# A change to a kernel

A Trainium2 kernel in Tile. Each change is traced through the code before it is run; then its result is given, and at the end why.

## The inputs

The reference program's inputs, by name, type and shape:

~~~text
x: float32 [4, 32, 128, 128]
L0_conv_norm1_w: float32 [1]
L0_conv_norm1_b: float32 [1]
L0_conv_Kcw: float32 [1, 32, 32, 17, 2]
L0_conv_Ksw: float32 [32, 1]
L0_conv_Qcw: float32 [1, 32, 32, 17, 2]
L0_conv_Qsw: float32 [32, 1]
L0_conv_Vcw: float32 [1, 32, 32, 17, 2]
L0_conv_Vsw: float32 [32, 1]
L0_conv_Pcw: float32 [32, 1, 64, 33, 2]
L0_conv_Psw: float32 [1, 32]
L0_conv_attn_w: float32 [1]
L0_conv_attn_b: float32 [1]
L0_conv_norm2_w: float32 [1]
L0_conv_norm2_b: float32 [1]
L0_conv_m0cw: float32 [1, 1, 64, 33, 2]
L0_conv_m0sw: float32 [1, 1]
L0_conv_m1cw: float32 [1, 1, 64, 33, 2]
L0_conv_m1sw: float32 [1, 1]
L0_conv_mon_w: float32 [1]
L0_conv_mon_b: float32 [1]
L1_attn_W1: float32 [256, 16]
L1_attn_b1: float32 [16]
L1_attn_w2: float32 [16, 1]
L1_attn_b2: float32 [1]
L1_ffn_router_w: float32 [128, 8]
L1_ffn_router_b: float32 [8]
L1_ffn_expert_w: float32 [8, 128, 128]
L1_ffn_expert_b: float32 [8, 128]
~~~

## The kernel

This version passes the check below. Parts that the changes do not touch are left out, as marked.

~~~python
import numpy as np
import concourse.bass as bass
import concourse.tile as tile
from concourse import mybir
from concourse.masks import make_identity
F32 = mybir.dt.float32
AF = mybir.ActivationFunctionType
ALU = mybir.AluOpType
AX = mybir.AxisListType
PSUM = bass.MemoryType.PSUM
P = 128
B, T, H, C = 4, 32, 128, 128
NH = 32
KX, KY = 64, 33
KA = 17
GI = 8
NPIX = H * C
A = 16
GROUP_SIZES = (6, 5, 5)
DSCALE = 128.0
NE = 8
IC = 1024
NB = IC // P
QC = 512
QB = QC // P
(N1W, N1B, AW, AB, N2W, N2B, MW, MB, S0, S1, B2) = range(11)
B1, W2, RB = 11, 27, 43
NSMALL = 51
def _constants():
    w = np.arange(P)
    kx = np.concatenate([np.arange(32), np.arange(-32, 0)])
    ky = np.arange(KY)
    th = 2 * np.pi / P
    c, s = np.cos(th * np.outer(w, kx)), np.sin(th * np.outer(w, kx))
    rows = np.concatenate([c, -s, s, c, -c, s], 1)
    inv_rows = np.concatenate(
        [np.concatenate([c.T, -s.T], 0), np.concatenate([s.T, c.T], 0)], 1
    )
    angle = th * np.outer(w, ky)
    cols = np.concatenate([np.cos(angle), -np.sin(angle)], 1) / NPIX
    twice = np.where(ky == 0, 1.0, 2.0)[:, None]
    inv_cols = np.concatenate([twice * np.cos(angle.T), -twice * np.sin(angle.T)], 0)
    p = np.arange(P)
    same = (p[:, None] % 32 == np.arange(32)[None, :]).astype(np.float64)
    block = (p[:, None] // 32 == np.arange(4)[None, :]).astype(np.float64)
    by_p = np.concatenate([rows, inv_rows, cols, same, block], 1)
    return by_p.astype(np.float32), inv_cols.astype(np.float32)
NCONST = 384 + 256 + 2 * KY + 32 + 4
def _signs():
    groups = []
    a = 0
    for m in GROUP_SIZES:
        s = np.zeros((A + 1, 2**m), np.float32)
        for n in range(2**m):
            for i in range(m):
                s[a + i, n] = -1.0 if n >> i & 1 else 1.0
# ... lines 57 to 63 stand in the diff
    nc.vector.tensor_scalar(ve, var, eps, None, ALU.add)
    nc.gpsimd.tensor_tensor(out, ve, nhalf.to_broadcast([P, n]), ALU.pow)
def layer0(tc, x, kcw, qcw, vcw, pcw, m0cw, m1cw, heads, small_row, by_p, inv_cols, x1):
    nc = tc.nc
    pools = [tc.tile_pool(name="l0_const", bufs=1), tc.tile_pool(name="l0_ps", bufs=2, space=PSUM)]
    const, ps = (p.__enter__() for p in pools)
    cst = const.tile([P, NCONST], F32, name="cst")
    nc.sync.dma_start(out=cst, in_=by_p)
    icol = const.tile([2 * KY, P], F32, name="icol")
    nc.sync.dma_start(out=icol, in_=inv_cols)
    row_1, row_i, row_m = (cst[:, i : i + 128] for i in (0, 128, 256))
    inv_re, inv_im = cst[:, 384:512], cst[:, 512:640]
    cols = cst[:, 640 : 640 + 2 * KY]
    same = cst[:, 640 + 2 * KY : 672 + 2 * KY]
    block = cst[:, 672 + 2 * KY : 676 + 2 * KY]
    par = const.tile([P, NSMALL], F32, name="par")
    nc.sync.dma_start(out=par, in_=small_row.partition_broadcast(P))
    ident = const.tile([P, P], F32, name="ident")
    make_identity(nc, ident)
    mean_w = const.tile([P, P], F32, name="mean_w")
    nc.vector.memset(mean_w, 1.0 / NPIX)
    nhalf = const.tile([P, 1], F32, name="nhalf")
    nc.vector.memset(nhalf, -0.5)
    mcw = []
    for name, src in (("m0cw", m0cw), ("m1cw", m1cw)):
        t = const.tile([P, KY, 2], F32, name=f"{name}_t")
        for half in range(2):
            nc.scalar.dma_start(out=t[half * KX : (half + 1) * KX], in_=src)
        mcw.append(t)
    w_re = const.tile([P, KA, NH], F32, name="w_re")
    w_im = const.tile([P, KA, NH], F32, name="w_im")
    qk = const.tile([NH, NH], F32, name="qk")
    g_re = const.tile([P, 9, P], F32, name="g_re")
    g_im = const.tile([P, 9, P], F32, name="g_im")
    hs = const.tile([NH, 4], F32, name="hs")
    nc.scalar.dma_start(out=hs, in_=heads)
    ks, qs, vs, psw = (hs[:, i : i + 1] for i in range(4))
    pv = const.tile([NH, 1], F32, name="pv")
    nc.vector.tensor_mul(pv, psw, vs)
    with tc.tile_pool(name="l0_prep", bufs=1) as prep:
        def padded(src, name):
            raw = prep.tile([NH, 32, KA, 2], F32, name=f"{name}_raw")
            nc.sync.dma_start(out=raw, in_=src)
            out = []
            for ri in range(2):
                t = prep.tile([NH, KX, KA], F32, name=f"{name}_{ri}")
# ... lines 110 to 114 left out
                op = ALU.add if ri == 0 else ALU.subtract
                nc.vector.tensor_tensor(t[:, 1:, 0], c0[:, 1:], c0[:, :0:-1], op)
                nc.vector.tensor_scalar(t[:, 1:, 0], t[:, 1:, 0], 0.5, None, ALU.mult)
                if ri == 1:
                    nc.vector.memset(t[:, 0:1, 0], 0.0)
                out.append(t)
# ... lines 121 to 124 left out
        nc.vector.tensor_scalar(k_re, k_re, ks, None, ALU.add)
        nc.vector.tensor_scalar(q_re, q_re, qs, None, ALU.add)
# ... lines 127 to 129 left out
        for part, (a, b, c, d, op) in enumerate(
            (
                (q_re, k_re, q_im, k_im, ALU.add),
                (q_im, k_re, q_re, k_im, ALU.subtract),
            )
        ):
# ... lines 136 to 138 left out
            for half in range(2):
                view = wd[:, :, half, :].rearrange("n y x -> n x y")
                nc.vector.tensor_scalar(view, t1, 128.0, None, ALU.mult)
            nc.vector.tensor_scalar(wd[:, 0], wd[:, 0], 0.5, None, ALU.mult)
            dst = (w_re, w_im)[part]
            for y0 in range(0, KA, 16):
                n = min(16, KA - y0)
                pt = ps.tile([P, 16, NH], F32, name="pt", tag="a")
                for y in range(n):
                    nc.tensor.transpose(
                        pt[:, y, :],
                        wd[:, y0 + y].rearrange("n h x -> n (h x)"),
                        ident[:NH, :NH],
                    )
                nc.vector.tensor_copy(dst[:, y0 : y0 + n], pt[:, :n])
        nc.vector.memset(w_re[96:97, 0], 0.0)
        qk1 = prep.tile([NH, 1], F32, name="qk1")
        nc.vector.tensor_scalar(qk1, qs, ks, 128.0, ALU.mult, ALU.mult)
        qkd = prep.tile([NH, NH], F32, name="qkd")
        nc.vector.tensor_scalar(qkd, ident[:NH, :NH], qk1, None, ALU.mult)
        ones_n = prep.tile([NH, NH], F32, name="ones_n")
        nc.vector.memset(ones_n, 1.0)
        pq = ps.tile([NH, NH], F32, name="pq", tag="a")
        nc.tensor.matmul(pq, ones_n, qkd, start=True, stop=True)
        nc.vector.tensor_copy(qk, pq)
        pw = prep.tile([NH, KX, KY, 2], F32, name="pw")
        nc.sync.dma_start(out=pw, in_=pcw)
        p1 = prep.tile([NH, KX, KA], F32, name="p1")
        nc.vector.tensor_scalar(p1, pw[:, :, :KA, 0], psw, None, ALU.add)
        gd = prep.tile([NH, KY, P], F32, name="gd")
        for ri, (b, d, op) in enumerate(
            ((v_re, v_im, ALU.subtract), (v_im, v_re, ALU.add))
        ):
            g = gd[:, :, :KX].rearrange("n y x -> n x y")
            nc.vector.tensor_scalar(g, pw[:, :, :, ri], vs, None, ALU.mult)
            nc.vector.tensor_mul(t1, p1, b)
            nc.vector.tensor_mul(t2, pw[:, :, :KA, 1], d)
            nc.vector.tensor_tensor(t1, t1, t2, op)
            nc.vector.tensor_tensor(g[:, :, :KA], g[:, :, :KA], t1, ALU.add)
            nc.vector.tensor_copy(gd[:, :, KX:], gd[:, :, :KX])
            dst = (g_re, g_im)[ri]
            for q in range(4):
                n = len(range(q, KY, 4))
                nc.sync.dma_start(
                    out=dst[32 * q : 32 * q + 32, :n, :], in_=gd[:, q::4, :]
                )
    work = [
        tc.tile_pool(name="l0_big", bufs=2),
        tc.tile_pool(name="l0_grp", bufs=2),
        tc.tile_pool(name="l0_small", bufs=4),
    ]
    big, grp, small = (p.__enter__() for p in work)
    pools += work
# ... lines 192 to 198 left out
    def image_means(src):
        n = src.shape[1]
        s = small.tile([P, n], F32, name="s", tag=f"s{n}")
        nc.vector.tensor_reduce(s, src, AX.X, ALU.add)
        m = ps.tile([P, n], F32, name="m", tag="stat")
        nc.tensor.matmul(m, mean_w, s, start=True, stop=True)
        return m
    def inorm(src, out, w=None, b=None):
        n = src.shape[1]
        full = [P, n, C]
        m = image_means(src)
        nc.vector.tensor_tensor(out, src, m.unsqueeze(2).to_broadcast(full), ALU.subtract)
        sq = grp.tile(full, F32, name="sq", tag="sq", bufs=2)
        nc.scalar.activation(sq, out, AF.Square)
        v = image_means(sq)
        r = small.tile([P, n], F32, name="r", tag="r")
        _inv_std(nc, small, r, v, 1e-5, nhalf)
        if w is not None:
            nc.vector.tensor_scalar(r, r, w, None, ALU.mult)
        nc.vector.tensor_mul(out, out, r.unsqueeze(2).to_broadcast(full))
        if b is not None:
            nc.scalar.activation(out, out, AF.Identity, bias=b)
    def transform(images, mirrored=None):
        z = grp.tile([P, 2, GI, KY], F32, name="z", tag="z", bufs=4)
        for k in range(0, GI, 4):
            pi = ps.tile([P, 4, P], F32, name="pi", tag="a")
            for j in range(4):
                nc.tensor.transpose(pi[:, j], images[k + j], ident)
            it = grp.tile([P, 4, P], F32, name="it", tag="z", bufs=4)
            evacuate(it, pi)
            pz = ps.tile([P, 4, 2, KY], F32, name="pz", tag="b")
            for j in range(4):
                nc.tensor.matmul(pz[:, j], it[:, j], cols, start=True, stop=True)
            evacuate(z[:, :, k : k + 4], pz.rearrange("w t r y -> w r t y"))
        px = ps.tile([P, GI, KY], F32, name="px", tag="a")
        nc.tensor.matmul(px, row_1, z[:, 0], start=True, stop=False)
        nc.tensor.matmul(px, row_i, z[:, 1], start=False, stop=True)
        pxi = ps.tile([P, GI, KY], F32, name="pxi", tag="b")
        nc.tensor.matmul(pxi, row_i, z[:, 0], start=True, stop=False)
        nc.tensor.matmul(pxi, row_m, z[:, 1], start=False, stop=True)
        if mirrored is not None:
            pm = ps.tile([P, GI], F32, name="pm", tag="stat")
            nc.tensor.matmul(pm, row_1, z[:, 0, :, KY - 1], start=True, stop=True)
            nc.vector.tensor_copy(mirrored, pm)
        return px, pxi
    def inverse(spec, take):
        v = grp.tile([P, GI, 2, KY], F32, name="v", tag="z", bufs=4)
        for ri, rows in enumerate((inv_re, inv_im)):
            pv2 = ps.tile([P, GI, KY], F32, name="pv2", tag="ab"[ri])
            nc.tensor.matmul(pv2, rows, spec, start=True, stop=True)
            evacuate(v[:, :, ri], pv2)
        for k in range(0, GI, 4):
            pt = ps.tile([2 * KY, 4, P], F32, name="pt", tag="a")
            for j in range(4):
                nc.tensor.transpose(pt[:, j], v[:, k + j].rearrange("w r y -> w (r y)"), ident)
            vt = grp.tile([2 * KY, 4, P], F32, name="vt", tag="z", bufs=4)
            evacuate(vt, pt)
            four = ps.tile([P, 4, C], F32, name="four", tag="b")
# ... lines 257 to 259 left out
    for b in range(B):
        xt = big.tile([P, T, C], F32, name=f"x_{b}", tag="x")
# ... lines 262 to 265 left out
        def group_mean(parts):
            tot = small.tile([P, 32], F32, name="tot", tag="tot")
            nc.vector.tensor_reduce(tot, parts.rearrange("p k g -> p g k"), AX.X, ALU.add)
            m = ps.tile([P, 32], F32, name="gm", tag="stat")
            nc.tensor.matmul(m, mean_w, tot, start=True, stop=True)
# ... lines 271 to 273 left out
        def over(t):
            return t.unsqueeze(2).unsqueeze(1).to_broadcast([P, GI, 32, 4])
        parts = small.tile([P, T // GI, 32], F32, name="parts", tag="parts")
        for k in range(T // GI):
            sl = xt[:, k * GI : (k + 1) * GI]
            nc.vector.tensor_reduce(
                parts[:, k], sl.rearrange("p h (g f) -> p g h f", f=4), AX.XY, ALU.add
            )
        gm = group_mean(parts)
        parts = small.tile([P, T // GI, 32], F32, name="parts", tag="parts")
        for k in range(T // GI):
            sl = slice(k * GI, (k + 1) * GI)
            nc.vector.tensor_tensor(grouped(y[:, sl]), grouped(xt[:, sl]), over(gm), ALU.subtract)
            sq = grp.tile([P, GI, C], F32, name="sq", tag="sq", bufs=2)
            nc.scalar.activation(sq, y[:, sl], AF.Square)
            nc.vector.tensor_reduce(
                parts[:, k], sq.rearrange("p h (g f) -> p g h f", f=4), AX.XY, ALU.add
            )
        gv = group_mean(parts)
        gr = small.tile([P, 32], F32, name="gr", tag="gr")
        _inv_std(nc, small, gr, gv, 1e-5, nhalf)
        xn = big.tile([P, C, T], F32, name=f"xn_{b}", tag="xn", bufs=1)
# ... lines 296 to 298 left out
        for g in range(0, T, GI):
            yg = y[:, g : g + GI]
            nc.vector.tensor_tensor(grouped(yg), grouped(yg), over(gr), ALU.mult)
            inorm(
                yg,
                xn[:, :, g : g + GI].rearrange("w c t -> w t c"),
                par[:, N1W : N1W + 1],
                par[:, N1B : N1B + 1],
            )
            i = slice(g, g + GI)
            px, pxi = transform([xn[:, :, g + t] for t in range(GI)], xs[:, i])
            nc.scalar.copy(xf[:, :, i], px.rearrange("p t y -> p y t"))
# ... lines 311 to 314 left out
        so = ps.tile([T, T], F32, name="so", tag="stat")
        xh = small.tile([P, T], F32, name="xh", tag="xh")
        nc.vector.tensor_scalar(xh, xs, 0.5, None, ALU.mult)
# ... lines 318 to 321 left out
        nc.vector.tensor_tensor(
            sod,
            ident[:T, :T].unsqueeze(2).to_broadcast([T, T, T]),
            so.unsqueeze(1).to_broadcast([T, T, T]),
            ALU.mult,
        )
        sc = ps.tile([NH, T, T], F32, name="sc", tag="sc", bufs=1)
        for yy in range(KA):
            xs_b = xf[:, yy].unsqueeze(1).to_broadcast(tt)
            pa = grp.tile(tt, F32, name="pa", tag="pr", bufs=3)
            nc.vector.tensor_tensor(pa, xf[:, yy].unsqueeze(2).to_broadcast(tt), xs_b, ALU.mult)
            pb = grp.tile(tt, F32, name="pb", tag="pr", bufs=3)
            nc.gpsimd.tensor_tensor(pb, xi[:, yy].unsqueeze(2).to_broadcast(tt), xs_b, ALU.mult)
            for wt, pp in ((w_re, pa), (w_im, pb)):
                for h in range(2):
                    th = slice(16 * h, 16 * h + 16)
                    nc.tensor.matmul(
                        sc[:, th],
                        wt[:, yy],
                        pp[:, th],
                        start=yy == 0 and wt is w_re,
                        stop=False,
                    )
        for h in range(2):
            th = slice(16 * h, 16 * h + 16)
# ... lines 347 to 350 left out
        mx = small.tile([NH, T], F32, name="mx", tag="mx")
        nc.vector.tensor_reduce(mx, sc, AX.X, ALU.max)
        nc.vector.tensor_tensor(ph, sc, mx.unsqueeze(2).to_broadcast(nn), ALU.subtract)
        nc.scalar.activation(ph, ph, AF.Exp)
        sm = small.tile([NH, T], F32, name="sm", tag="mx")
        nc.vector.tensor_reduce(sm, ph, AX.X, ALU.add)
        nc.vector.reciprocal(sm, sm)
        nc.vector.tensor_tensor(ph, ph, sm.unsqueeze(2).to_broadcast(nn), ALU.mult)
# ... lines 359 to 361 left out
        cp = small.tile([P, T], F32, name="cp", tag="cp")
        for h in range(2):
            th = slice(16 * h, 16 * h + 16)
            cm = ps.tile([P, 16, T], F32, name="cm", tag="a")
            nc.tensor.matmul(cm, pv.to_broadcast([NH, P]), pr[0:NH, th], start=True, stop=True)
            cd = grp.tile([P, 16, T], F32, name="cd", tag="z", bufs=4)
            nc.vector.tensor_tensor(
                cd, cm, same.unsqueeze(1).to_broadcast([P, 16, T]), ALU.mult
            )
            nc.vector.tensor_reduce(cp[:, th], cd, AX.X, ALU.add)
        bd = small.tile([P, 4, T], F32, name="bd", tag="bd", bufs=2)
        nc.vector.tensor_tensor(
            bd,
            block.unsqueeze(2).to_broadcast([P, 4, T]),
            cp.unsqueeze(1).to_broadcast([P, 4, T]),
            ALU.mult,
        )
        for c0 in range(0, C, 16):
            px = ps.tile([P, 4, P], F32, name="px", tag="a")
            for q in range(4):
                c1 = c0 + 4 * q
                nc.tensor.transpose(
                    px[:, q], xn[:, c1 : c1 + 4, :].rearrange("w c t -> w (c t)"), ident
                )
            xp = grp.tile([P, 4, P], F32, name="xp", tag="z", bufs=4)
            evacuate(xp, px)
            sk = ps.tile([P, 16, T], F32, name="sk", tag="b")
# ... lines 389 to 393 left out
            nc.vector.tensor_tensor(yv, yv, sk.rearrange("w c t -> w t c"), ALU.add)
        yf = big.tile([P, T, KY], F32, name=f"yf_{b}", tag="yf", bufs=1)
        for yy in range(KY):
            q, k = yy % 4, yy // 4
            pq = slice(32 * q, 32 * q + 32)
            for h in range(2):
                th = slice(16 * h, 16 * h + 16)
                mix = grp.tile([P, 2, 16, T], F32, name="mix", tag="pr", bufs=3)
                for ri, (gw, xx) in enumerate(((g_re, xf), (g_im, xi))):
                    mp = ps.tile([P, 16, T], F32, name="mp", tag="b" if ri else "a")
                    nc.tensor.matmul(mp, gw[pq, k, :], pr[pq, th], start=True, stop=True)
                    nc.vector.tensor_tensor(
                        mix[:, ri],
                        mp,
                        xx[:, yy].unsqueeze(1).to_broadcast([P, 16, T]),
                        ALU.mult,
                    )
                nc.vector.tensor_reduce(
                    yf[:, th, yy], mix.rearrange("p r t s -> p t r s"), AX.XY, ALU.add
                )
        for g in range(0, T, GI):
            yg = y[:, g : g + GI]
            full = [P, GI, C]
            def add_p(k, four):
                i = slice(g + k, g + k + 4)
                nc.vector.tensor_tensor(y[:, i], y[:, i], four, ALU.add)
            inverse(yf[:, g : g + GI], add_p)
            inorm(yg, yg, par[:, AW : AW + 1], par[:, AB : AB + 1])
            an = grp.tile(full, F32, name="an", tag="an", bufs=4)
            act = grp.tile(full, F32, name="act", tag="act", bufs=4)
            inorm(yg, an, par[:, N2W : N2W + 1], par[:, N2B : N2B + 1])
            for layer, (m, mo) in enumerate(((an, act), (act, an))):
                cw = mcw[layer]
                px, pxi = transform([m[:, t, :] for t in range(GI)])
                modes = [P, GI, KY]
                spec = grp.tile(modes, F32, name="spec", tag="spec")
                im = grp.tile(modes, F32, name="im", tag="z", bufs=4)
                for ri, (dst, src) in enumerate(((spec, px), (im, pxi))):
                    nc.vector.tensor_tensor(
                        dst, src, cw[:, :, ri].unsqueeze(1).to_broadcast(modes), ALU.mult
                    )
                nc.gpsimd.tensor_tensor(spec, spec, im, ALU.add)
                inverse(spec, lambda k, four: evacuate(mo[:, k : k + 4], four))
                inorm(mo, mo)
                skip = par[:, (S0, S1)[layer] : (S0, S1)[layer] + 1]
                nc.vector.scalar_tensor_tensor(
                    mo.rearrange("w t c -> w (t c)"),
                    m.rearrange("w t c -> w (t c)"),
                    skip,
                    mo.rearrange("w t c -> w (t c)"),
                    ALU.mult,
                    ALU.add,
                )
                if layer == 0:
                    nc.scalar.activation(mo, mo, AF.Gelu)
            inorm(an, an, par[:, MW : MW + 1], par[:, MB : MB + 1])
            xg = xt[:, g : g + GI]
            nc.gpsimd.tensor_tensor(xg, xg, yg, ALU.add)
            nc.vector.tensor_tensor(xg, xg, an, ALU.add)
            nc.sync.dma_start(out=x1[b, g : g + GI].rearrange("t w c -> w t c"), in_=xg)
    for p in reversed(pools):
        p.__exit__(None, None, None)
def layer1(tc, x1, w1t_in, signs, vec17, expert_w, expert_b, router_w, small_row, out):
    nc = tc.nc
    nblk = T
    pools = [
        tc.tile_pool(name="l1_const", bufs=1),
        tc.tile_pool(name="l1_keys", bufs=2),
        tc.tile_pool(name="l1_work", bufs=2),
        tc.tile_pool(name="l1_small", bufs=3),
        tc.tile_pool(name="l1_ps", bufs=1, space=PSUM),
    ]
    const, keys, work, small, ps = (p.__enter__() for p in pools)
    tc.keep_in_program_order(nc.scalar.preload_act_table_set("natural_log_exp_and_others"))
    ident = const.tile([P, P], F32, name="ident1")
    make_identity(nc, ident)
    par = const.tile([P, NSMALL], F32, name="par1")
    nc.sync.dma_start(out=par, in_=small_row.partition_broadcast(P))
    nhalf = const.tile([P, 1], F32, name="nhalf1")
    nc.vector.memset(nhalf, -0.5)
    wr = const.tile([P, NE], F32, name="wr")
    nc.sync.dma_start(out=wr, in_=router_w)
    we = const.tile([P, NE, C], F32, name="we")
    nc.scalar.dma_start(out=we, in_=expert_w.rearrange("e d c -> d e c"))
    ebd = const.tile([NB * NE, NB, C], F32, name="ebd")
    nc.gpsimd.memset(ebd, 0.0)
    for k in range(NB):
        nc.scalar.dma_start(out=ebd[k * NE : (k + 1) * NE, k], in_=expert_b)
    later = const.tile([P, P], F32, name="later")
    nc.gpsimd.memset(later, 1.0)
    nc.gpsimd.affine_select(
        out=later,
        in_=later,
        compare_op=ALU.is_gt,
        fill=0.0,
        base=0,
        pattern=[[1, P]],
        channel_multiplier=-1,
    )
# ... lines 493 to 669 stand in the diff
        for h in range(2):
            last = i0 + h * QB + QB - 1
            for jb in range(last + 1):
                units.append((c, h, jb, max(0, jb - (i0 + h * QB)) * P, jb == last))
# ... lines 674 to 714 stand in the diff
        if jb == 0:
# ... lines 716 to 785 stand in the diff
    import concourse.bacc as bacc
    from concourse.bass_utils import run_bass_kernel_spmd
    l0 = {k[8:]: np.asarray(v) for k, v in inputs.items() if k.startswith("L0_conv_")}
    l1 = {k[3:]: np.asarray(v) for k, v in inputs.items() if k.startswith("L1_")}
    by_p, inv_cols = _constants()
    row = [l0[k] for k in ("norm1_w", "norm1_b", "attn_w", "attn_b", "norm2_w", "norm2_b")]
    row += [l0["mon_w"], l0["mon_b"], l0["m0sw"], l0["m1sw"], l1["attn_b2"]]
    row += [l1["attn_b1"], l1["attn_w2"], l1["ffn_router_b"]]
    heads = [l0["Ksw"], l0["Qsw"], l0["Vsw"], l0["Psw"].reshape(NH, 1)]
    arrays = {
        "x": np.asarray(inputs["x"]),
        "kcw": l0["Kcw"][0],
        "qcw": l0["Qcw"][0],
        "vcw": l0["Vcw"][0],
        "pcw": l0["Pcw"][:, 0],
        "m0cw": l0["m0cw"][0, 0],
        "m1cw": l0["m1cw"][0, 0],
        "heads": np.concatenate(heads, 1),
        "small_row": np.concatenate([r.reshape(-1) for r in row]),
        "by_p": by_p,
        "inv_cols": inv_cols,
        "w1t": np.transpose(l1["attn_W1"].reshape(2, P, A), (2, 0, 1)),
        "signs": _signs(),
        "vec17": np.stack(
            [
                np.concatenate([l1["attn_b1"].reshape(-1), np.zeros(1, np.float32)]),
                np.concatenate([l1["attn_w2"].reshape(-1), l1["attn_b2"].reshape(-1)]),
            ],
            1,
        ),
# ... lines 816 to 819 left out
    arrays = {f"in_{k}": np.ascontiguousarray(v) for k, v in arrays.items()}
# ... lines 821 to 825 left out
    out = nc.dram_tensor("out", (B, T, H, C), F32, kind="ExternalOutput").ap()
    with tile.TileContext(nc) as tc, tc.tile_pool(
        name="dram", bufs=1, space=bass.MemoryType.DRAM
    ) as dram:
        x1 = dram.tile([B, T, H, C], F32, name="x1")
# ... lines 831 to 836 left out
        layer1(
            tc,
            x1,
            *(t[k] for k in ("w1t", "signs", "vec17", "expert_w", "expert_b", "router_w", "small_row")),
# ... lines 841 to 844 left out
~~~

## The check

Each version is built for the chip and then run in the instruction-level simulator with its race detector on. The run must end, and the outputs must be finite and agree with the reference within bounds. A version can fail by a data race, a semaphore race, a deadlock, NaN or inf, wrong values, a read of memory that it has not written, or a refusal by the build. The simulator fills memory that was never written with NaN and refuses most reads of bytes that still belong to an earlier tile. Tile gives a tile its slot at its first write; tiles of one tag take their slots in the order in which the code first writes them, while other ready work may be reordered; a deadlock over slots is found when the kernel is built.

## Change 1, to the kernel above

~~~diff
--- before.py
+++ after.py
@@ -57,7 +57,7 @@
         groups.append(s)
         a += m
     groups[0][A] = 1.0
-    return np.concatenate([groups[0], groups[0], *groups[1:], *groups[1:]], 1)
+    return np.concatenate(groups, 1)
 def _inv_std(nc, small, out, var, eps, nhalf):
     n = out.shape[1]
     ve = small.tile([P, n], F32, name="ve", tag=f"ve{n}")
@@ -493,177 +493,177 @@
     rank = const.tile([P, NE], F32, name="rank")
     for e in range(NE):
         nc.vector.memset(rank[:, e : e + 1], float(NE - e))
+    centre = const.tile([P, P + 1], F32, name="centre")
+    nc.vector.tensor_scalar(centre[:, :P], ident, 1.0 / C, None, ALU.subtract)
+    nc.vector.memset(centre[:, P:], 1.0 / C)
     def misc(name):
         return ps.tile([P, 512], F32, name=name, tag="m")
-    sg = const.tile([A + 1, 2 * P], F32, name="sg")
+    sg = const.tile([A + 1, P], F32, name="sg")
     nc.sync.dma_start(out=sg, in_=signs)
     w1t = const.tile([A, 2, P], F32, name="w1t")
     nc.sync.dma_start(out=w1t, in_=w1t_in)
     v17 = const.tile([A + 1, 2], F32, name="v17")
     nc.sync.dma_start(out=v17, in_=vec17)
-    mq, mk, kbias, kmul = [], [], [], []
-    for n in range(2):
-        cols = slice(n * P, (n + 1) * P)
-        for s, dst in ((0, mq), (1, mk)):
-            pm = misc("pm")
-            nc.tensor.matmul(pm[:, :P], w1t[:, s], sg[:A, cols], start=True, stop=True)
-            dst.append(const.tile([P, P], F32, name=f"m{s}{n}"))
-            nc.vector.tensor_copy(dst[n], pm[:, :P])
-        pv = misc("pv")
-        nc.tensor.matmul(pv[:, :2], sg[:, cols], v17, start=True, stop=True)
-        sgv = const.tile([P, 2], F32, name=f"sgv{n}")
-        nc.vector.tensor_copy(sgv, pv[:, :2])
-        kbias.append(sgv[:, 0:1])
-        kmul.append(const.tile([P, 1], F32, name=f"kmul{n}"))
-        nc.vector.tensor_scalar(kmul[n], sgv[:, 1:2], 1.0 / DSCALE, None, ALU.mult)
-    def layer_norm(src, dst):
-        full = [P, NB, C]
-        s = small.tile([P, NB], F32, name="s", tag="ln_s")
-        nc.vector.tensor_reduce(s, src, AX.X, ALU.add)
-        nc.vector.tensor_scalar(s, s, 1.0 / C, None, ALU.mult)
-        d = work.tile(full, F32, name="d", tag="ln_d", bufs=1)
-        nc.vector.tensor_tensor(d, src, s.unsqueeze(2).to_broadcast(full), ALU.subtract)
-        sq = work.tile(full, F32, name="sq", tag="ln_sq", bufs=1)
-        nc.gpsimd.tensor_tensor(sq, d, d, ALU.mult)
-        v = small.tile([P, NB], F32, name="v", tag="ln_s")
-        nc.vector.tensor_reduce(v, sq, AX.X, ALU.add)
-        nc.vector.tensor_scalar(v, v, 1.0 / C, None, ALU.mult)
+    mq, mk = (const.tile([P, P], F32, name=n) for n in ("mq", "mk"))
+    for s, dst in ((0, mq), (1, mk)):
+        pm = misc("pm")
+        nc.tensor.matmul(pm[:, :P], w1t[:, s], sg[:A], start=True, stop=True)
+        nc.vector.tensor_copy(dst, pm[:, :P])
+    pv = misc("pv")
+    nc.tensor.matmul(pv[:, :2], sg, v17, start=True, stop=True)
+    sgv = const.tile([P, 2], F32, name="sgv")
+    nc.vector.tensor_copy(sgv, pv[:, :2])
+    kbias = sgv[:, 0:1]
+    kmul = const.tile([P, 1], F32, name="kmul")
+    nc.vector.tensor_scalar(kmul, sgv[:, 1:2], 1.0 / DSCALE, None, ALU.mult)
+    def norm_pieces(src, dst):
+        st = small.tile([P, NB, 6], F32, name="st", tag="ln_st")
+        mv = small.tile([P, NB, 2], F32, name="mv", tag="ln_mv")
         r = small.tile([P, NB], F32, name="r", tag="ln_r")
-        _inv_std(nc, small, r, v, 1e-5, nhalf)
-        nc.vector.tensor_tensor(dst, d, r.unsqueeze(2).to_broadcast(full), ALU.mult)
-    def transposed(src):
-        xt = work.tile([P, IC], F32, name="xt", tag="xt")
-        for k in range(0, NB, 4):
-            pt = misc("pt")
-            for j in range(4):
-                nc.tensor.transpose(pt[:, j * P : (j + 1) * P], src[:, k + j, :], ident)
-            nc.vector.tensor_copy(xt[:, k * P : (k + 4) * P], pt)
-        return xt
+        def stats(k0):
+            for k in range(k0, k0 + 4):
+                nc.vector.bn_stats(st[:, k], src[:, k])
+        def scale():
+            for k in range(NB):
+                nc.vector.bn_aggr(mv[:, k], st[:, k])
+            _inv_std(nc, small, r, mv[:, :, 1], 1e-5, nhalf)
+        def apply(k0):
+            for k in range(k0, k0 + 4):
+                nc.vector.tensor_scalar(
+                    dst[:, k], src[:, k], mv[:, k, 0:1], r[:, k : k + 1], ALU.subtract, ALU.mult
+                )
+        return [
+            (False, lambda: stats(0)),
+            (False, lambda: stats(4)),
+            (False, scale),
+            (False, lambda: apply(0)),
+            (False, lambda: apply(4)),
+        ]
+    def transpose_half(src, xt, h):
+        pt = misc("pt")
+        for j in range(4):
+            nc.tensor.transpose(pt[:, j * P : (j + 1) * P], src[:, 4 * h + j, :], ident)
+        nc.vector.tensor_copy(xt[:, h * 512 : (h + 1) * 512], pt)
     def prepare(b, i0, own):
-        kx, km = own
-        xc = work.tile([P, NB, C], F32, name="xc", tag="xc", bufs=3)
+        kx, ke, kf = own
+        xc = work.tile([P, NB, C], F32, name="xc", tag="xc", bufs=4)
         nc.sync.dma_start(out=xc, in_=x1[b, i0 : i0 + NB].rearrange("t w c -> w t c"))
         xn = work.tile([P, NB, C], F32, name="xn", tag="xn", bufs=1)
-        layer_norm(xc, xn)
-        nc.gpsimd.tensor_scalar(kx[:, i0 : i0 + NB], xn, 1.0, None, ALU.add)
-        xt = transposed(xn)
-        qm = []
-        for n in range(2):
-            qm.append(work.tile([P, IC], F32, name=f"qm{n}", tag=f"qm{n}"))
-            for h in range(2):
-                c = slice(h * 512, (h + 1) * 512)
-                i = slice(i0 * P + h * 512, i0 * P + (h + 1) * 512)
-                for m, dst, bias in ((mk[n], km[n][:, i], kbias[n]), (mq[n], qm[n][:, c], 0.0)):
-                    pz = misc("pz")
-                    nc.tensor.matmul(pz, m, xt[:, c], start=True, stop=True)
-                    nc.scalar.activation(dst, pz, AF.Exp, bias=bias)
-                second = km[n][64:, i]
-                nc.vector.tensor_scalar(second, second, kmul[n][64:], None, ALU.mult)
-        return xc, qm
+        xt = work.tile([P, IC], F32, name="xt", tag="xt", bufs=1)
+        qe, qf = (work.tile([P, IC], F32, name=n, tag=n) for n in ("qe", "qf"))
+        def exchange(dst, src):
+            nc.sync.dma_start(out=dst[:64], in_=src[64:])
+            nc.sync.dma_start(out=dst[64:], in_=src[:64])
+        def plus_one():
+            nc.gpsimd.tensor_scalar(kx[:, i0 : i0 + NB], xn, 1.0, None, ALU.add)
+        def as_keys(h):
+            i = slice(i0 * P + h * 512, i0 * P + (h + 1) * 512)
+            pz = misc("pz")
+            nc.tensor.matmul(pz, mk, xt[:, h * 512 : (h + 1) * 512], start=True, stop=True)
+            nc.scalar.activation(ke[:, i], pz, AF.Exp, bias=kbias)
+            ks = work.tile([P, 512], F32, name="ks", tag="ks", bufs=1)
+            nc.vector.tensor_scalar(ks, ke[:, i], kmul, None, ALU.mult)
+            exchange(kf[:, i], ks)
+        def as_queries(h):
+            i = slice(h * 512, (h + 1) * 512)
+            pz = misc("pz")
+            nc.tensor.matmul(pz, mq, xt[:, i], start=True, stop=True)
+            nc.scalar.activation(qe[:, i], pz, AF.Exp)
+            exchange(qf[:, i], qe[:, i])
+        norm = norm_pieces(xc, xn)
+        pieces = [(False, lambda: None)] * 2 + norm[:4]
+        pieces.append((True, lambda: (norm[4][1](), transpose_half(xn, xt, 0))))
+        pieces.append((True, lambda: (plus_one(), transpose_half(xn, xt, 1))))
+        for h in range(2):
+            pieces.append((True, lambda h=h: as_keys(h)))
+            pieces.append((True, lambda h=h: as_queries(h)))
+        return xc, (qe, qf), pieces
     def finish(b, i0, xc, att):
-        full = [P, NB, C]
-        at = work.tile(full, F32, name="at", tag="at", bufs=1)
-        for h in range(2):
-            pa = misc("pa")
-            for k in range(QB):
-                nc.tensor.transpose(
-                    pa[:, k * P : (k + 1) * P], att[h][:, k * P : (k + 1) * P], ident
-                )
-            pk = pa.rearrange("p (k c) -> p k c", c=C)
-            den = small.tile([P, QB], F32, name="den", tag="den")
-            nc.vector.tensor_reduce(den, pk, AX.X, ALU.add)
-            nc.vector.tensor_scalar(den, den, 1.0 / C, None, ALU.mult)
-            rden = small.tile([P, QB], F32, name="rden", tag="rden")
-            nc.vector.tensor_scalar(rden, den, 1e-10, None, ALU.add)
-            nc.vector.reciprocal(rden, rden)
-            for k in range(QB):
-                nc.vector.tensor_scalar(
-                    at[:, h * QB + k],
-                    pk[:, k],
-                    den[:, k : k + 1],
-                    rden[:, k : k + 1],
-                    ALU.subtract,
-                    ALU.mult,
-                )
-        nc.gpsimd.tensor_tensor(xc, xc, at, ALU.add)
-        x2 = work.tile(full, F32, name="x2", tag="xn", bufs=1)
-        layer_norm(xc, x2)
-        x2t = transposed(x2)
         fe = [P, NB, NE]
         def over_e(t):
             return t.unsqueeze(2).to_broadcast(fe)
         def stat(tag):
             return small.tile([P, NB], F32, name=tag, tag=tag)
-        pl = misc("pl")[:, : NB * NE].rearrange("p (k e) -> p k e", e=NE)
-        for k in range(NB):
-            nc.tensor.matmul(pl[:, k], x2t[:, k * P : (k + 1) * P], wr, start=True, stop=True)
-        pb = small.tile(fe, F32, name="pb", tag="pb")
-        nc.vector.tensor_tensor(
-            pb, pl, par[:, RB : RB + NE].unsqueeze(1).to_broadcast(fe), ALU.add
+        def attention(k0):
+            pa = misc("pa")[:, : 2 * (C + 1)].rearrange("p (k c) -> p k c", c=C + 1)
+            for k in range(2):
+                q = (k0 + k) % QB * P
+                nc.tensor.matmul(
+                    pa[:, k], att[(k0 + k) // QB][:, q : q + P], centre, start=True, stop=True
+                )
+            rden = small.tile([P, 2, 1], F32, name="rden", tag="rden")
+            nc.vector.tensor_scalar(rden, pa[:, :, C:], 1e-10, None, ALU.add)
+            nc.vector.reciprocal(rden, rden)
+            for k in range(2):
+                nc.vector.scalar_tensor_tensor(
+                    xc[:, k0 + k], pa[:, k, :C], rden[:, k], xc[:, k0 + k], ALU.mult, ALU.add
+                )
+        x2 = work.tile([P, NB, C], F32, name="x2", tag="x2", bufs=1)
+        x2t = work.tile([P, IC], F32, name="x2t", tag="x2t", bufs=1)
+        pb, hot1, hot2, v, wgt = (
+            small.tile(fe, F32, name=n, tag=n) for n in ("pb", "hot1", "hot2", "hot_v", "wgt")
         )
-        mx = stat("mx")
-        nc.vector.tensor_reduce(mx, pb, AX.X, ALU.max)
-        nc.vector.tensor_tensor(pb, pb, over_e(mx), ALU.subtract)
-        nc.scalar.activation(pb, pb, AF.Exp)
-        sm = stat("sm")
-        nc.vector.tensor_reduce(sm, pb, AX.X, ALU.add)
-        nc.vector.reciprocal(sm, sm)
-        nc.vector.tensor_tensor(pb, pb, over_e(sm), ALU.mult)
-        hot, top = [], []
-        for n in range(2):
-            t = stat(f"top{n}")
-            nc.vector.tensor_reduce(t, pb, AX.X, ALU.max)
-            v = small.tile(fe, F32, name="v", tag="hot_v")
-            nc.vector.tensor_tensor(v, pb, over_e(t), ALU.is_equal)
+        top1, top2, vm, w1 = (stat(n) for n in ("top1", "top2", "vm", "w1"))
+        wt = small.tile([NB * NE, P], F32, name="wt", tag="wt", bufs=1)
+        def logits():
+            pl = misc("pl")[:, : NB * NE].rearrange("p (k e) -> p k e", e=NE)
+            for k in range(NB):
+                nc.tensor.matmul(pl[:, k], x2t[:, k * P : (k + 1) * P], wr, start=True, stop=True)
+            nc.vector.tensor_tensor(
+                pb, pl, par[:, RB : RB + NE].unsqueeze(1).to_broadcast(fe), ALU.add
+            )
+        def greatest(top, hot):
+            nc.vector.tensor_reduce(top, pb, AX.X, ALU.max)
+            nc.vector.tensor_tensor(v, pb, over_e(top), ALU.is_equal)
             nc.vector.tensor_tensor(v, v, rank.unsqueeze(1).to_broadcast(fe), ALU.mult)
-            vm = stat("vm")
             nc.vector.tensor_reduce(vm, v, AX.X, ALU.max)
-            h = small.tile(fe, F32, name="h", tag=f"hot{n}")
-            nc.vector.tensor_tensor(h, v, over_e(vm), ALU.is_equal)
-            if n == 0:
-                nc.vector.scalar_tensor_tensor(pb, h, -2.0, pb, ALU.mult, ALU.add)
-            hot.append(h)
-            top.append(t)
-        tot = stat("tot")
-        nc.vector.tensor_add(tot, top[0], top[1])
-        nc.vector.reciprocal(tot, tot)
-        for h, t in zip(hot, top):
-            nc.vector.tensor_mul(t, t, tot)
-            nc.vector.tensor_tensor(h, h, over_e(t), ALU.mult)
-        wgt = small.tile(fe, F32, name="wgt", tag="wgt")
-        nc.vector.tensor_add(wgt, hot[0], hot[1])
-        pw = misc("pw")[: NB * NE, :P]
-        nc.tensor.transpose(pw, wgt.rearrange("p k e -> p (k e)"), ident)
-        wt = small.tile([NB * NE, P], F32, name="wt", tag="wt", bufs=1)
-        nc.vector.tensor_copy(wt, pw)
-        for k0 in range(0, NB, 4):
+            nc.vector.tensor_tensor(hot, v, over_e(vm), ALU.is_equal)
+        def first():
+            greatest(top1, hot1)
+            nc.vector.scalar_tensor_tensor(pb, hot1, -1e30, pb, ALU.mult, ALU.add)
+        def second():
+            greatest(top2, hot2)
+            nc.vector.tensor_tensor(top2, top2, top1, ALU.subtract)
+            nc.scalar.activation(top2, top2, AF.Exp)
+        def weights():
+            nc.vector.tensor_scalar(w1, top2, 1.0, None, ALU.add)
+            nc.vector.reciprocal(w1, w1)
+            nc.vector.tensor_tensor(top2, top2, w1, ALU.mult)
+            nc.vector.tensor_tensor(hot1, hot1, over_e(w1), ALU.mult)
+            nc.vector.tensor_tensor(hot2, hot2, over_e(top2), ALU.mult)
+            nc.vector.tensor_add(wgt, hot1, hot2)
+        def weights_t():
+            pw = misc("pw")[: NB * NE, :P]
+            nc.tensor.transpose(pw, wgt.rearrange("p k e -> p (k e)"), ident)
+            nc.vector.tensor_copy(wt, pw)
+        def biases(k0):
             pe = misc("pe").rearrange("p (k c) -> p k c", c=C)
             nc.tensor.matmul(pe, wt, ebd[:, k0 : k0 + 4], start=True, stop=True)
             nc.vector.tensor_tensor(xc[:, k0 : k0 + 4], xc[:, k0 : k0 + 4], pe, ALU.add)
-        for k in range(NB):
-            xe = work.tile([P, NE, C], F32, name="xe", tag="ln_sq", bufs=1)
-            for e0 in range(0, NE, 4):
-                px = misc("px").rearrange("p (e c) -> p e c", c=C)
-                nc.tensor.matmul(
-                    px, x2t[:, k * P : (k + 1) * P], we[:, e0 : e0 + 4], start=True, stop=True
-                )
-                nc.vector.tensor_tensor(
-                    xe[:, e0 : e0 + 4],
-                    px,
-                    wgt[:, k, e0 : e0 + 4].unsqueeze(2).to_broadcast([P, 4, C]),
-                    ALU.mult,
-                )
-            nc.gpsimd.tensor_tensor(xe[:, 0:4], xe[:, 0:4], xe[:, 4:8], ALU.add)
-            nc.gpsimd.tensor_tensor(xe[:, 0:2], xe[:, 0:2], xe[:, 2:4], ALU.add)
+        def experts(k, e0):
+            px = misc("px").rearrange("p (e c) -> p e c", c=C)
+            nc.tensor.matmul(
+                px, x2t[:, k * P : (k + 1) * P], we[:, e0 : e0 + 4], start=True, stop=True
+            )
+            xe = work.tile([P, 4, C], F32, name="xe", tag="xe", bufs=3)
+            nc.vector.tensor_tensor(
+                xe, px, wgt[:, k, e0 : e0 + 4].unsqueeze(2).to_broadcast([P, 4, C]), ALU.mult
+            )
+            nc.vector.tensor_tensor(xe[:, 0:2], xe[:, 0:2], xe[:, 2:4], ALU.add)
             nc.gpsimd.tensor_tensor(xe[:, 0], xe[:, 0], xe[:, 1], ALU.add)
             nc.gpsimd.tensor_tensor(xc[:, k], xc[:, k], xe[:, 0], ALU.add)
-        nc.scalar.dma_start(out=out[b, i0 : i0 + NB].rearrange("t w c -> w t c"), in_=xc)
-    def begin(b, i0, own):
-        if i0 == 0:
-            kx = keys.tile([P, nblk, C], F32, name=f"kx_{b}", tag="kx")
-            km = [keys.tile([P, nblk * P], F32, name=f"km{n}_{b}", tag=f"km{n}") for n in range(2)]
-            own = (kx, km)
-        return (own, *prepare(b, i0, own))
+            if k == NB - 1 and e0:
+                nc.sync.dma_start(out=out[b, i0 : i0 + NB].rearrange("t w c -> w t c"), in_=xc)
+        pieces = [(True, lambda k=k: attention(k)) for k in range(0, NB, 2)]
+        pieces += norm_pieces(xc, x2)
+        pieces += [(True, lambda h=h: transpose_half(x2, x2t, h)) for h in range(2)]
+        pieces += [(True, logits), (False, first), (False, second), (False, weights)]
+        pieces += [(True, weights_t)]
+        pieces += [(True, lambda k=k: biases(k)) for k in range(0, NB, 4)]
+        pieces += [
+            (True, lambda k=k, e=e: experts(k, e)) for k in range(NB) for e in range(0, NE, 4)
+        ]
+        return pieces
     chunks = [(b, i0) for b in range(B) for i0 in range(0, nblk, NB)]
     units = []
     for c, (b, i0) in enumerate(chunks):
@@ -674,41 +674,43 @@
     state = {}
     sums = {}
     live = {}
-    order = {}
-    def in_order(engine, ins):
-        if engine in order:
-            tc.add_manual_dep(
-                ins.ins,
-                order[engine].ins.name,
-                mybir.DependencyInfo(mybir.DependencyClass.NoSync, mybir.DependencyReason.DATA),
-                reason="order",
-            )
-        order[engine] = ins
+    def begin(c):
+        b, i0 = chunks[c]
+        if i0 == 0:
+            own = (keys.tile([P, nblk, C], F32, name=f"kx_{b}", tag="kx"),) + tuple(
+                keys.tile([P, nblk * P], F32, name=f"{n}_{b}", tag=n) for n in ("ke", "kf")
+            )
+        else:
+            own = state[c - 1][0]
+        xc, qs, pieces = prepare(b, i0, own)
+        state[c] = (own, xc, qs)
+        return pieces
     def operands(u, part):
         c, h, jb, lo, _ = units[u]
-        (_, km), _, qm = state[c]
+        k, q = state[c][0][1 + part], state[c][2][part]
         j = slice(jb * P, (jb + 1) * P)
         i = slice(h * QC + lo, (h + 1) * QC)
-        r0 = 64 * part
-        yield 0, km[0][r0 : r0 + 64, j], qm[0][r0 : r0 + 64, i]
-        for g in range(2):
-            r = r0 + 32 * g
-            yield 1 + g, km[1][r : r + 32, j], qm[1][r : r + 32, i]
+        for g, r0, n in ((0, 0, 64), (1, 64, 32), (2, 96, 32)):
+            r0 = (r0 + 64 * part) % P
+            yield g, k[r0 : r0 + n, j], q[r0 : r0 + n, i]
     def products(u):
         todo = []
         if u < len(units):
-            live[u, "d"] = ps.tile([P, 3, 512], F32, name="d", tag="d")
-            todo.append([(live[u, "d"], u, *o) for o in operands(u, 0)])
-        if u > 0:
-            live[u - 1, "n"] = ps.tile([P, 3, 512], F32, name="n", tag="n")
-            todo.append([(live[u - 1, "n"], u - 1, *o) for o in operands(u - 1, 1)])
+            d = ps.tile([P, 3, 512], F32, name="d", tag="d")
+            live[u, "d"] = d
+            todo.append([(d[:, g, units[u][3] :], g, k, q) for g, k, q in operands(u, 0)])
+        if 0 <= u - 1 < len(units):
+            n = ps.tile([P, 1, 512], F32, name="n0", tag="n0"), ps.tile(
+                [P, 2, 512], F32, name="n1", tag="n1"
+            )
+            live[u - 1, "n"] = n
+            dst = (n[0][:, 0], n[1][:, 0], n[1][:, 1])
+            todo.append([(dst[g][:, units[u - 1][3] :], g, k, q) for g, k, q in operands(u - 1, 1)])
         for groups in ((0,), (1, 2)):
             for part in todo:
-                for dst, v, g, kk, qq in part:
+                for o, g, k, q in part:
                     if g in groups:
-                        lo = units[v][3]
-                        ins = nc.tensor.matmul(dst[:, g, lo:], kk, qq, start=True, stop=True)
-                        in_order("PE", ins)
+                        nc.tensor.matmul(o, k, q, start=True, stop=True)
     def attend(u):
         c, h, jb, lo, is_last = units[u]
         kx = state[c][0][0]
@@ -716,70 +718,78 @@
             sums[c, h] = ps.tile([P, 512], F32, name="po", tag="o")
         po = sums[c, h]
         e = live.pop((u, "e"))
-        ins = nc.tensor.matmul(
+        nc.tensor.matmul(
             po[:, lo:], kx[:, jb], e[:, lo:], start=jb == 0, stop=is_last, skip_group_check=True
         )
-        in_order("PE", ins)
         if is_last:
             att = work.tile([P, QC], F32, name="att", tag="att", bufs=4)
             nc.vector.tensor_copy(att, po)
             sums[c, h] = att
-            if h == 1:
-                return c
-        return None
-    state[0] = begin(*chunks[0], None)
-    done = None
-    for u in range(len(units) + 4):
-        products_due = u <= len(units)
-        if products_due:
+    starts = []
+    u0 = 0
+    for c in range(1, len(chunks)):
+        starts.append((max(0, u0 - 4), c))
+        u0 += sum(1 for v in units if v[0] == c - 1)
+    for _, piece in begin(0):
+        piece()
+    todo, ending = [], []
+    with tc.manual_schedule():
+        for u in range(len(units) + 4):
             products(u)
-        if u < len(units):
-            lo = units[u][3]
-            r = work.tile([P, 3, QC], F32, name="r", tag="r", bufs=3)
-            live[u, "r"] = r
-            d = live.pop((u, "d"))
-            in_order(
-                "ACT",
-                nc.scalar.activation(r[:, :, lo:], d[:, :, lo:], AF.Ln, scale=1.0 / DSCALE),
-            )
-        if 0 <= u - 1 < len(units):
-            v = u - 1
-            lo = units[v][3]
-            r, n = live.pop((v, "r")), live.pop((v, "n"))
-            for g in (slice(0, 1), slice(1, 3)):
-                nc.vector.tensor_tensor(r[:, g, lo:], n[:, g, lo:], r[:, g, lo:], ALU.mult)
-            e = work.tile([P, QC], F32, name="e", tag="e", bufs=5)
-            live[v, "e"] = e
-            nc.gpsimd.tensor_tensor(e[:, lo:], r[:, 0, lo:], r[:, 1, lo:], ALU.add)
-            nc.gpsimd.tensor_tensor(e[:, lo:], e[:, lo:], r[:, 2, lo:], ALU.add)
-        if u < len(units):
-            lo = units[u][3]
-            r = live[u, "r"]
-            in_order(
-                "ACT", nc.scalar.activation(r[:, :, lo:], r[:, :, lo:], AF.Exp, scale=-1.0)
-            )
-        if 0 <= u - 2 < len(units):
-            v = u - 2
-            c, h, jb, lo, _ = units[v]
-            e = live[v, "e"]
-            in_order("ACT", nc.scalar.activation(e[:, lo:], e[:, lo:], AF.Exp))
-            if jb >= chunks[c][1] + h * QB:
-                nc.gpsimd.tensor_tensor(e[:, lo : lo + P], e[:, lo : lo + P], later, ALU.mult)
-        if 0 <= u - 4 < len(units):
-            c = attend(u - 4)
-            if c is not None:
-                done = (c, u)
-        if done is not None and u == done[1] + 1:
-            c = done[0]
-            finish(*chunks[c], state[c][1], [sums[c, h] for h in range(2)])
-            done = None
-        if u < len(units) and units[u][1] == 1 and units[u][2] == 2:
-            c = units[u][0] + 1
-            if c < len(chunks):
-                state[c] = begin(*chunks[c], state[c - 1][0])
-    if done is not None:
-        c = done[0]
-        finish(*chunks[c], state[c][1], [sums[c, h] for h in range(2)])
+            if u < len(units):
+                lo = units[u][3]
+                r = work.tile([P, 3, QC], F32, name="r", tag="r", bufs=3)
+                live[u, "r"] = r
+                d = live.pop((u, "d"))
+                nc.scalar.activation(r[:, :, lo:], d[:, :, lo:], AF.Ln, scale=1.0 / DSCALE)
+            if 0 <= u - 1 < len(units):
+                v = u - 1
+                lo = units[v][3]
+                r, n = live.pop((v, "r")), live.pop((v, "n"))
+                for g, part in ((slice(0, 1), n[0]), (slice(1, 3), n[1])):
+                    nc.vector.tensor_tensor(r[:, g, lo:], part[:, :, lo:], r[:, g, lo:], ALU.mult)
+                e = work.tile([P, QC], F32, name="e", tag="e", bufs=5)
+                live[v, "e"] = e
+                nc.gpsimd.tensor_tensor(e[:, lo:], r[:, 0, lo:], r[:, 1, lo:], ALU.add)
+                nc.gpsimd.tensor_tensor(e[:, lo:], e[:, lo:], r[:, 2, lo:], ALU.add)
+            if u < len(units):
+                lo = units[u][3]
+                r = live[u, "r"]
+                nc.scalar.activation(r[:, :, lo:], r[:, :, lo:], AF.Exp, scale=-1.0)
+            if 0 <= u - 2 < len(units):
+                c, h, jb, lo, _ = units[u - 2]
+                e = live[u - 2, "e"]
+                nc.scalar.activation(e[:, lo:], e[:, lo:], AF.Exp)
+                if jb >= chunks[c][1] + h * QB:
+                    nc.gpsimd.tensor_tensor(e[:, lo : lo + P], e[:, lo : lo + P], later, ALU.mult)
+            if 0 <= u - 4 < len(units):
+                attend(u - 4)
+                c, h, _, _, is_last = units[u - 4]
+                if is_last and h == 1:
+                    ending.append(c)
+            if starts and u >= starts[0][0] and not todo:
+                todo = begin(starts.pop(0)[1])
+            if ending and not isinstance(ending[0], list):
+                c = ending[0]
+                ending[0] = finish(*chunks[c], state[c][1], [sums[c, h] for h in range(2)])
+            uses_pe = False
+            if todo:
+                uses_pe, piece = todo.pop(0)
+                piece()
+            for _ in range(2 if len(ending) > 1 else 1):
+                if ending and ending[0] and not (uses_pe and ending[0][0][0]):
+                    pe, piece = ending[0].pop(0)
+                    uses_pe = uses_pe or pe
+                    piece()
+                    if not ending[0]:
+                        ending.pop(0)
+                        break
+        while ending:
+            if not isinstance(ending[0], list):
+                c = ending[0]
+                ending[0] = finish(*chunks[c], state[c][1], [sums[c, h] for h in range(2)])
+            for _, piece in ending.pop(0):
+                piece()
     for p in reversed(pools):
         p.__exit__(None, None, None)
 def kernel(**inputs):
~~~

### Trace

1. Hunks in order.
- `_signs`: returns [17, 128], groups of 64, 32 and 32 columns, without duplicates.
- Layer 1 constants: new `centre` [128, 129]; `sg` halves; single `mq`, `mk`, `kbias`, `kmul`.
- `norm_pieces`, `prepare`, `finish` return lists of pieces. Tags: `xc` bufs 3 to 4; new `qe`, `qf`, `ks`, `x2`, `x2t`, `xe`; `exchange` DMAs and the `out` store go on `nc.sync`.
- `in_order` is removed; keys become `kx`, `ke`, `kf`; PSUM tag `n` splits into `n0` and `n1`.
- The main loop sits in `tc.manual_schedule()`, and `starts`, `todo` and `ending` deal out the pieces.

2. Values of keys and queries. Does `kf` reproduce the old duplicated rows? `exchange(kf[:, i], ks)` puts scaled group 0 on rows 64:128, group 1 on 0:32 and group 2 on 32:64. `operands` with part 1 gives r0 = 64, 0, 32 for g = 0, 1, 2, which matches. `qf` gets the same swap without the scale, as the old `qm` had none. Both halves of each destination are written.

3. Values in `finish`. `att[..][:, q:q+P]` as the stationary operand against `centre` gives x minus its mean in columns 0:128 and the mean in column 128, the old `pk - den` and `den`. The `pa` view is 258 floats, inside one bank. The router weights 1/(1+exp(l2-l1)) and exp(l2-l1) times that equal the old renormalised top two. Every GpSimd operand is SBUF, and each VectorE instruction has at most one PSUM tensor input. On `bn_stats` and `bn_aggr` operand shapes the Trainium skill does not say.

4. PSUM. `m` 1, `d` 3, `n0` 1, `n1` 2, `o` 1 make 8 banks, the whole of it. The six products of a trip come from different row tiles but write six different banks: `d[:, 0..2]`, `n[0][:, 0]`, `n[1][:, 0..1]`.

5. SBUF in bytes per partition, small tiles rounded up to 32.
- keys: 3 x 16384 x 2 = 98304.
- work: `xc` 16384, `xn` 4096, `xt` 4096, `qe` and `qf` 16384, `ks` 2048, `x2` 4096, `x2t` 4096, `xe` 6144, `att` 8192, `r` 18432, `e` 10240 = 94208.
- const: 512+224+32+32+4096+4096+512+32+544+512+1024+32+1024+32+32 = 12736.
- small: 576+192+96+96+96+3840+384+512 = 5792.

The total is 211040. The Trainium skill, SBUF — State Buffer, gives about 208 KiB usable. It fits with less than 2 KiB spare, too little for a fifth `xc` slot of 4096.

6. Unit numbering. Chunks with i0 = 0, 8, 16, 24 hold 4+8, 12+16, 20+24, 28+32 = 12, 28, 44, 60 units, so chunks begin at u = 0, 12, 40, 84, 144, 156, 184, 228. `starts` gives c1 at 0, c2 at 8, c3 at 36, c4 at 80, c5 at 140, c6 at 152, c7 at 180. `prepare` has 12 pieces, indices 6 to 11 marked PE. c2 is held by `not todo` until u = 12. Are keys and queries ready in time? c1's last piece runs at u = 11 and its first `products` at u = 12; c5's last piece runs at 151 for use at 156. Both are in time.

7. Two-slot tags. `qe` of chunk c is first written at start + 9 and needs chunk c-2 done: c2 at 21 against last read 12, c3 at 45 against 40, c5 at 149 against 144, c6 at 161 against 156. Each slot is already free. Keys of batch 2 are first written at 231, long after batch 0's last `attend` at 147.

8. Pace of `finish`. It has 4+5+2+4+1+2+16 = 34 pieces. `uses_pe = uses_pe or pe` allows one PE piece a trip, even when two chunks are queued, and none on a trip where a `todo` piece is PE.
- Finish 0 starts at 15, is blocked at 18 to 23 and 42 to 47, and ends at 60.
- Finish 1 runs from 61, is blocked at 86 to 91, and ends at 100.
- Finish 2 runs from 101 to 134.

`xc` has four slots, and `xc` of chunk c is written by the load inside `begin(c)`. c4 at 80 needs chunk 0's slot (free at 60), c5 at 140 chunk 1's (100), c6 at 152 chunk 2's (134). All three are met.

9. Finish 3 against `begin(7)`. Unit 143 is attended at u = 147.
- 147 to 151: blocked by c5's PE pieces.
- 152 to 155: `attention`; 156, 157, 158: pieces 4, 5, 6.
- 159: chunk 4 joins `ending`, pieces 7 and 8 run.
- 160 to 163: `transpose_half` blocked by c6's PE pieces.
- 164, 165: the transposes; 166: `logits` and `first`; 167: `second` and `weights`; 168: `weights_t`; 169, 170: `biases`.
- 171 onward: one `experts` piece a trip; the fifteenth runs at 185, and the sixteenth is blocked at 186 to 191 by c7's PE pieces and runs at 192.

At u = 180 `todo` is empty and `begin(7)` issues `nc.sync.dma_start(out=xc, in_=x1[...])`. Is a slot free? Chunk 3's `xc` is live until the store in `experts(7, 4)` at 192. Chunks 4, 5 and 6 have not begun their `finish`. All four slots are held.

10. Can the wait resolve? The store that frees chunk 3's slot, `nc.sync.dma_start(out=out[b, ...], in_=xc)`, is written after the load on the same SP queue. On VectorE, c7's `bn_stats(st[:, k], src[:, k])` at u = 182 needs the load and stands before the `experts` multiplies of 182 to 192, which the store needs through the GpSimd adds into `xc`. The Trainium skill, PSUM — Partial Sum Buffer, states that the VectorE queue is strict FIFO. The loop is enclosed by `tc.manual_schedule()`, which takes the place of the removed `in_order` edges and fixes the written order. About the exact behaviour of that call the Trainium skill does not say. In written order the load waits for the store, and the store waits behind the load: a cycle over the `xc` slots.

11. Remaining tags. `att` has four slots: chunk 5's first half is written at 171 into a slot freed by `attention` at 153, its second half at 187 into one freed at 155. `x2`, `x2t` and `wt` are used by one `finish` at a time, since only `ending[0]` is expanded. `xn`, `xt` and `ks` are consumed within one `prepare`. Tag `m` is written and drained inside a single piece.

12. Weighing. Values, banks and space close in steps 2 to 5, the space narrowly, so a refusal for space or for an operand remains a small possibility ahead of everything else. The slot cycle at u = 180 follows from the printed counts alone and holds on any schedule that keeps the written order. The forecast is a deadlock over the `xc` slots at chunk 7's load, found when the kernel is built.

Verdict before the run: it deadlocks (chance of passing: 7 in 100).

### Result

The version deadlocked.

~~~text
DeadlockException: Deadlock detected!
Tile xc_13927 (needed by I-13928, InstDMACopy from kernel.py::550) is waiting for a slot of tag 'xc' (without tag= or offset=, a tile's tag is its name) of pool 'l1_work' (bufs=4); all of that tag's slots are held by xc_10057, xc_11236, xc_12806, xc_13136.
Tile px_14024 (needed by I-14025, InstMatmult from kernel.py::645) is waiting for a slot of tag 'm' of pool 'l1_ps' (bufs=1); all of that tag's slots are held by px_13993.
If the tiles on a line above must be live at the same time, raise bufs= for their tag or give some of them another tag.
  line 837, in kernel: with tile.TileContext(nc) as tc, tc.tile_pool(
~~~

## Trying a fix

Steps 9 and 10 found it. `xc_13927` is the load of chunk 7; its four named holders are chunks 3 to 6 under `bufs=4`. `px_14024`, waiting on tag `m` behind `px_13993`, belongs to the same stall. `begin` has to wait until four chunks earlier is finished.

~~~diff
--- before.py
+++ after.py
@@ -734,4 +734,5 @@
         piece()
     todo, ending = [], []
+    finished = 0
     with tc.manual_schedule():
         for u in range(len(units) + 4):
@@ -768,5 +769,5 @@
                 if is_last and h == 1:
                     ending.append(c)
-            if starts and u >= starts[0][0] and not todo:
+            if starts and u >= starts[0][0] and not todo and starts[0][1] < finished + 4:
                 todo = begin(starts.pop(0)[1])
             if ending and not isinstance(ending[0], list):
@@ -783,4 +784,5 @@
                     piece()
                     if not ending[0]:
+                        finished += 1
                         ending.pop(0)
                         break
~~~

Chunk 3 now stores at 186 and chunk 7 begins at 187, ready at 198 for use at 228. The gate also holds chunk 10 from 296 to 299, and chunks 11, 12, 14 and 15 to 334, 369, 444 and 479, each ready before its first unit. Recounted `att` and `qe` slots stay free in time, and space is unchanged. The remaining risk is a race or wrong value that the deadlock hid. Chance of passing: 82 in 100.

The patched version passed the check.

The run confirms that the deadlock is gone and that nothing it hid fails the check; the patched version was not run on a chip. It does not test the hand-counted trips. The gate cures the fault and gives up some lead: chunk 7's load moves from 180 to 187. The other place is a fifth `xc` slot, which needs 4096 bytes where step 5 leaves less than 2 KiB, so other tiles would have to shrink.

## Why change 1 failed

The rule comes from the code and the message: in a fixed written order, where the holders' last accesses wait behind the new tile's first write, a tag needs as many slots as it has tiles live at once. The earlier kernel wrote chunk c's `finish` whole, after the `begin` of chunk c+1 and before that of chunk c+2, so at most two `xc` tiles were live in the written order and `bufs=3` sufficed.

On a chip. The build stops while the instructions are being ordered, so no program exists and nothing reaches a chip.

The trace in hindsight. Steps 8 to 10 decided it: the load at u = 180 against the store at 192 recounts correctly. One slip, in step 7: "`qe` of chunk c is first written at start + 9 and needs chunk c-2 done: c2 at 21 against last read 12". `qe` is last read at 11, 39, 143 and 155; the values 12, 40, 144 and 156 belong to `qf`. The finding there stands. Step 10 rested on a reading of `tc.manual_schedule()` as keeping the written order; the message and the pass are consistent with it. The patched version keeps the `bn_stats` and `bn_aggr` lines, which settles the operand doubt of step 3 for this check.

To carry over. When a change spreads a producer and its final consumer over loop trips in a fixed written order, run the schedule by hand past the first batch boundary, and count the live tiles of each tag at every first write against `bufs`.
